# A change to a kernel

A Trainium2 kernel in raw Bass. Each change is traced through the code before it is run; then its result is given, and at the end why.

## The inputs

From the reference program:

~~~python
kernel_name = 'mk_seq_postln_d1_jaxref_r4_957358'
_drawn_inputs = setup_inputs
def setup_inputs(seed: int=0):
    np.random.seed(seed)
    _w = jnp.asarray
    def _L0_attn_setup():
        import jax, jax.numpy as jnp
        import numpy as np
        N_HEAD = 16
        def _rope_cos_sin(T, D):
            half = D // 2
            i = jnp.arange(half, dtype=jnp.float32)
            alpha = 1.0 / 10000.0 ** (2.0 * i / D)
            ang = jnp.arange(T, dtype=jnp.float32)[:, None] * alpha
            return (jnp.cos(ang), jnp.sin(ang))
        def _apply_rope(t, cos, sin):
            half = t.shape[-1] // 2
            xr, xi = (t[..., :half], t[..., half:])
            return jnp.concatenate([xr * cos - xi * sin, xr * sin + xi * cos], axis=-1)
        key = jax.random.key(seed)
        ks = jax.random.split(key, 5)
        B, T, C = (4, 512, 256)
        s = 0.02
        x = jax.random.normal(ks[0], (B, T, C), jnp.float32)
        wq = jax.random.normal(ks[1], (C, C), jnp.float32) * s
        wk = jax.random.normal(ks[2], (C, C), jnp.float32) * s
        wv = jax.random.normal(ks[3], (C, C), jnp.float32) * s
        wp = jax.random.normal(ks[4], (C, C), jnp.float32) * s
        zb = jnp.zeros((C,), jnp.float32)
        return {'x': x, 'wq': wq, 'bq': zb, 'wk': wk, 'bk': zb, 'wv': wv, 'bv': zb, 'wp': wp, 'bp': zb}
    _L0_attn_in = _L0_attn_setup()
    def _L0_ffn_setup():
        import jax, jax.numpy as jnp
        import numpy as np
        TOP_K = 8
        NUM_EXPERTS = 32
        HIDDEN = 256
        EXPERT_DIM = 128
        key = jax.random.key(seed)
        k1, k2, k3, k4 = jax.random.split(key, 4)
        hidden_states = jax.random.normal(k1, (1, 512, HIDDEN), dtype=jnp.float32)
        gate_w = jax.random.normal(k2, (NUM_EXPERTS, HIDDEN), dtype=jnp.float32) * 0.02
        gate_up_w = jax.random.normal(k3, (NUM_EXPERTS, 2 * EXPERT_DIM, HIDDEN), dtype=jnp.float32) * 0.02
        down_w = jax.random.normal(k4, (NUM_EXPERTS, HIDDEN, EXPERT_DIM), dtype=jnp.float32) * 0.02
        return {'hidden_states': hidden_states, 'gate_w': gate_w, 'gate_up_w': gate_up_w, 'down_w': down_w}
    _L0_ffn_in = _L0_ffn_setup()
    _d = {'L0_attn_x': _L0_attn_in['x'], 'L0_attn_wq': _L0_attn_in['wq'], 'L0_attn_bq': _L0_attn_in['bq'], 'L0_attn_wk': _L0_attn_in['wk'], 'L0_attn_bk': _L0_attn_in['bk'], 'L0_attn_wv': _L0_attn_in['wv'], 'L0_attn_bv': _L0_attn_in['bv'], 'L0_attn_wp': _L0_attn_in['wp'], 'L0_attn_bp': _L0_attn_in['bp'], 'L0_ffn_gate_w': _L0_ffn_in['gate_w'], 'L0_ffn_gate_up_w': _L0_ffn_in['gate_up_w'], 'L0_ffn_down_w': _L0_ffn_in['down_w']}
    _x0 = _d['L0_attn_x']
    _d['L0_attn_x'] = jax.random.normal(jax.random.fold_in(jax.random.key(seed), 1), (16, 512, 256), dtype=_x0.dtype)
    del _x0
    return _d
def setup_inputs(seed=0):
    import zlib
    import numpy as np
    out = dict(_drawn_inputs(seed))
    spreads = {'L0_attn_bq': (0.0, 0.8),
     'L0_attn_bk': (0.0, 0.8),
     'L0_attn_bv': (0.0, 0.1),
     'L0_attn_bp': (0.0, 0.1)}
    factors = {'L0_attn_wq': 8.0,
     'L0_attn_wk': 8.0,
     'L0_attn_wv': 4.666,
     'L0_ffn_gate_w': 8.0,
     'L0_ffn_gate_up_w': 8.0,
     'L0_ffn_down_w': 8.0}
    for name, (base, spread) in spreads.items():
        noise = np.random.default_rng([zlib.crc32(name.encode()), seed]).standard_normal(out[name].shape)
        drawn = base * np.exp(spread * noise) if base else spread * noise
        out[name] = jnp.asarray(drawn.astype(out[name].dtype))
    for name, factor in factors.items():
        out[name] = (out[name] * factor).astype(out[name].dtype)
    return out
~~~

## The kernel

This version passes the check below. Parts that the changes do not touch are left out, as marked.

~~~python
from contextlib import ExitStack
import numpy as np
import concourse.bass as bass
import concourse.mybir as mybir
F32 = mybir.dt.float32
BF16 = mybir.dt.bfloat16
F16 = mybir.dt.float16
I32 = mybir.dt.int32
ALU = mybir.AluOpType
ACT = mybir.ActivationFunctionType
AX = mybir.AxisListType
P = 128
B, T, C = 16, 512, 256
H, D = 16, 16
E, F, TOPK = 32, 128, 8
NT = T // P
NC = C // P
# ... lines 18 to 23 left out
DV = D + 1
# ... lines 25 to 50 left out
LE = STEPS // NQ
PLACES = [(4, 0), (4, 2), (5, 0), (5, 2), (6, 0), (6, 2), (7, 0), (7, 2), (0, 0), (0, 2), (1, 0)]
MSLOT = {at: m for m, at in enumerate(PLACES)}
# ... lines 54 to 94 stand in the diff
NXR = 20
def uses_before(n):
    return [k for k in range(n) if HOMES[k] == HOMES[n]]
GROUP_OF = [g for g in range(NG) for _ in range(NSLOT[g])]
def batch_group(b):
    return [g for g, (lo, hi) in enumerate(GROUPS) if lo <= b < hi][0]
def table_of(i):
    return [g for g, (lo, hi) in enumerate(GROUPS) if hi == i]
# ... lines 103 to 109 stand in the diff
def prep_step(i, e):
    if e % LE != PREP_K:
        return None
# ... lines 113 to 116 left out
def odd_plan():
    bank, at = {}, [0]
# ... lines 119 to 121 left out
    for kc in range(NC):
        take(0, "x", 0, kc)
# ... lines 124 to 131 left out
    for m, (k, place) in enumerate(PLACES):
        if k >= MHALF:
            take(0, "max", 1, m)
    for i in range(B + 2):
        for e in range(STEPS):
            g, k = e // LE, e % LE
            end, nxt = 1 <= i <= B, i <= B - 2
            for place in range(3):
                if place == 0 and e == SLOT_TABLE_OUT and table_of(i - 1):
                    take(i, "table", i - 1)
# ... lines 142 to 164 left out
            if prep_step(i, e):
                stage, p = prep_step(i, e)
                if p + E * stage in range(1, E + 1):
                    take(i, "gu", p + E * stage - 1)
                    take(i, "dn", p + E * stage - 1)
# ... lines 170 to 173 left out
def odd_bank(*job):
    return ODD_BANK[job]
def build(nc, x, wq, bq, wk, bk, wv, bv, wp, bp, gate_w, gate_up_w, down_w,
          cos_t, sin_t, ident_h, mask_h, route_h, zeros_h, out, NB=B):
    parts_dram = nc.dram_tensor("qk_parts", [B, 2, H * KS, T], BF16, kind="Internal").ap()
    att_dram = nc.dram_tensor("attention", [B, H, 2, D, T], F32, kind="Internal").ap()
    x1_dram = nc.dram_tensor("x1_scratch", [B, T, C], F32, kind="Internal").ap()
    rec_dram = nc.dram_tensor("reciprocals", [B, H, T], F32, kind="Internal").ap()
    xsort = [nc.dram_tensor(f"x_sorted{k}", [NROW[k], RW // 2], I32, kind="Internal").ap() for k in range(NG)]
    ysort = [nc.dram_tensor(f"y_sorted{k}", [NROW[k], C], I32, kind="Internal").ap() for k in range(NG)]
    with ExitStack() as ctx:
        def sb(name, shape, dt=F32):
            return ctx.enter_context(nc.sbuf_tensor(name, shape, dt))
        def sem(name):
            return ctx.enter_context(nc.semaphore(name))
        gu_hi = sb("gu_hi", [P, E, NC, 2, F], F16)
        gu_lo = sb("gu_lo", [P, E, NC, 2, F], F16)
        dn = sb("dn", [P, E, 2, C], F16)
        wqT = sb("wqT", [P, NC, C])
        wkT = sb("wkT", [P, NC, C])
        wvT = sb("wvT", [P, NC, C])
        wpT = sb("wpT", [P, NC, C])
        gateT = sb("gateT", [P, NC, E])
        cosT = sb("cosT", [P, T])
        sinT = sb("sinT", [P, T])
# ... lines 199 to 205 stand in the diff
        maskq = sb("maskq", [P, P], BF16)
        maskk = sb("maskk", [P, P], BF16)
        before = sb("before", [P, P], BF16)
        ones = sb("ones", [P, P], BF16)
        mgh = sb("mgh", [P, E])
        tiny = sb("tiny", [P, 48])
        tcol, st2 = [tiny[:, 0:6], tiny[:, 40:46]], tiny[:, 6:12]
        mv2, ve2, rs2 = tiny[:, 12:16].rearrange("p (r k) -> p r k", r=2), tiny[:, 16:18], tiny[:, 18:20]
# ... lines 214 to 219 stand in the diff
        base0 = [route[:, 2 + g * E:2 + (g + 1) * E] for g in range(NG)]
        stacks = sb("stacks", [P, 2, 3, 4, T], BF16)
        qs, ks = (stacks[:, n, :, :, :] for n in range(2))
        vx = sb("vx", [P, 2 * VW])
        pT = [sb("pT0", [P, 4, T]), sb("pT1", [P, 4, T - P])]
        work = sb("work", [P, 3 * T])
        xin = sb("xin", [P, NT, C])
        xTden = sb("xTden", [P, NC, T])
        ynum = sb("ynum", [P, NC, T])
        den = sb("den", [P, H * T // P])
        qf = sb("qf", [P, 2, T])
        pbuf = sb("pbuf", [P, 2, 3, T], BF16)
        yev = sb("yev", [P, T])
# ... lines 233 to 235 left out
        mrow = sb("mrow", [12, T], BF16)
        x1 = sb("x1", [P, NT, C])
        x1T = sb("x1T", [P, NC, T])
# ... lines 239 to 250 left out
        base = sb("base", [P, E])
        idx = sb("idx", [P, B, NT * TOPK], I32)
        cum = [eq[:, at:at + 16 + E] for at in (E * MB, E * MB + 16 + E)]
# ... lines 254 to 260 stand in the diff
        xhl = sb("xhl", [P, NT, RW], F16)
        xhl_words = xhl[:, :, :].rearrange("p t c -> p (t c)")
        xhl_w = xhl_words.bitcast(F32).rearrange("p (t c) -> p t c", t=NT)[:, :, C:C + E]
        xhl_rows = xhl_words.bitcast(I32).rearrange("p (t c) -> p t c", t=NT)
# ... lines 265 to 279 left out
        def row_views(dt, width):
            return [home.bitcast(dt)[:, k * 2 * width:(k + 1) * 2 * width].rearrange("p (m c) -> p m c", m=2)
                    for home, count in row_homes for k in range(count)]
        xnat = row_views(F16, RW)
        xw = [v[:, :, C:C + E] for v in row_views(F32, RW // 2)]
        xrows = row_views(I32, RW // 2)
        yg = stacks[:, :, :, :, :].rearrange("p n r h t -> p (n r h t)").bitcast(F32).rearrange("p (r k c) -> p r k c", r=NYG, k=TOPK)
        xT = pT[0][:, :, :].rearrange("p h t -> p (h t)").bitcast(F16).rearrange("p (r k t) -> p r k t", r=NXT, k=2 * NC)
        hf = vx[:, 0:2 * T].rearrange("p (r t) -> p r t", r=2)
        hh = vx[:, 2 * T:3 * T].bitcast(F16).rearrange("p (r t) -> p r t", r=2)
        hl = vx[:, 3 * T:4 * T].bitcast(F16).rearrange("p (r t) -> p r t", r=2)
        ysb = [home[:, k * 2 * C:(k + 1) * 2 * C].rearrange("p (m c) -> p m c", m=2)
               for home, count in ((work, 3), (yev, 1)) for k in range(count)]
# ... lines 293 to 297 left out
        ps = ctx.enter_context(nc.psum_tensor("ps", [P, 8, 512], F32))
# ... lines 299 to 324 left out
        s_tcomp = sem("s_tcomp"); s_ttr = sem("s_ttr"); s_tab = sem("s_tab")
        s_hi = sem("s_hi"); s_lo = sem("s_lo")
        s_xs = [sem(f"s_xs{k}") for k in range(NXR)]
        s_xt = sem("s_xt"); s_xe = sem("s_xe")
        s_g = sem("s_g"); s_u = sem("s_u"); s_d = sem("s_d")
        s_th = sem("s_th"); s_t1 = sem("s_t1"); s_t2 = sem("s_t2"); s_hh = sem("s_hh"); s_h = sem("s_h")
        s_yc = [sem(f"s_yc{k}") for k in range(NYR)]
        s_ys = [sem(f"s_ys{k}") for k in range(NYR)]
# ... lines 333 to 348 left out
        def wait(eng, s, value):
            if value > 0:
                eng.wait_ge(s, value)
        def has(i, lo, hi):
            return lo <= i <= hi
# ... lines 354 to 361 left out
        def products(e, n):
            return dn[:, e:e + n, :, :].rearrange("p e a c -> p e (a c)").bitcast(F32)
# ... lines 364 to 373 left out
        class Table:
            def __init__(self, eng, row, top):
                self.eng, self.row, self.top = eng, row, top
# ... lines 377 to 386 stand in the diff
                for k in range(count):
                    self.values[n + k] = self.eng.snap(self.regs[k], min_val=0, max_val=self.top[g])
            def __call__(self, n):
                if n not in self.values:
                    self.load(n)
# ... lines 392 to 394 left out
        def _(sp):
            def constants():
                for dst, src in ((cosT[:, :], cos_t), (sinT[:, :], sin_t)):
                    sp.dma_start(dst, src).then_inc(s_cst, 16)
                for dst, src in ((bqc, bq), (bkc, bk)):
                    for r in range(2):
                        sp.dma_start(dst[:, r:r + 1], src.rearrange("(h r j o) -> r h j o", h=H, r=2, o=1)[r]).then_inc(s_cst, 16)
                for kc in range(NC):
                    sp.dma_start(bvc[:, kc:kc + 1], bv.rearrange("(n p o) -> n p o", p=P, o=1)[kc]).then_inc(s_cst, 16)
                sp.dma_start(bias[:, :], bp.rearrange("(o c) -> o c", o=1).to_broadcast([P, C])).then_inc(s_cst, 16)
# ... lines 405 to 408 left out
            for n, src in enumerate((wq, wk)):
                for r in range(2):
                    sp.dma_start(x1T[:, n, r * C:(r + 1) * C],
                                 src.rearrange("(h r j) c -> r h j c", h=H, r=2)[r]).then_inc(s_wnat, 16)
# ... lines 413 to 418 left out
            for g in range(NG):
                sp.dma_start(xsort[g][E * RS[g]:E * RS[g] + BLK, :].rearrange("(a b) c -> a (b c)", a=16),
                             zeros_h.rearrange("(a b) c -> a (b c)", a=16)).then_inc(s_tail, 16)
            def load_stack(m):
# ... lines 423 to 426 left out
                for n, dst in enumerate((qs, ks)):
                    sp.dma_start(dst[0:KS, r, :, :],
# ... lines 429 to 444 left out
            def reciprocals_in(b):
# ... lines 446 to 449 left out
                for c in range(NC):
                    src = rec_dram[b][8 * c:8 * c + 8, :].rearrange("h (o t) -> h o t", o=1).to_broadcast([8, D, T])
                    sp.dma_start(xTden[:, c, :], src).then_inc(s_yd, 16)
            def numerators_in(b):
                wait(sp, s_rot, 4 * min(b + 3, NB))
                wait(sp, s_prj, 2 * b)
                for c in range(NC):
                    sp.dma_start(ynum[:, c, :], att_dram[b][8 * c:8 * c + 8, 0]).then_inc(s_yd, 16)
            def write_parts(b, n):
                runs = (((0, 3, 0), (3, 2, 0), (5, 1, 0)), ((0, 3, 0), (3, 2, 1), (5, 1, 2)))[n]
                wait(sp, s_pp, 2 * b + n + 1)
                dst = parts_dram[b, n].rearrange("(p r a) t -> r p a t", r=2, a=6)
                for half in range(2):
                    for at, count, part in runs:
                        src = parts(b, n)[:, half, part:part + count, :] if n == 0 else \
                            parts(b, n)[:, half, part:part + 1, :].to_broadcast([P, count, T])
# ... lines 466 to 478 stand in the diff
                if n >= 2 * S:
                    return
                g = GROUP_OF[n // 2]
                if n == 2 * SLOT0[g]:
                    wait(sp, s_scat, 512 * GROUPS[g][1])
                    wait(sp, s_tail, 16 * (NG + E * (g + 1)))
# ... lines 485 to 488 left out
                if n == LATER:
                    wait(sp, s_x1s, 16 * NB)
                    wait(sp, s_x1t, 2 * NB)
                    wait(sp, s_lo, NB)
                    wait(sp, s_prj, 2 * NB)
# ... lines 494 to 505 stand in the diff
                    wait(sp, s_x1s, 16 * NB)
                    wait(sp, s_rcb, 1)
# ... lines 508 to 525 left out
            def tails(i, e):
                at = i * STEPS + e
                for g, (lo, hi) in enumerate(GROUPS):
                    if 0 <= at - (hi + 1) * STEPS - SLOT_TAILS < E:
                        clear_tail(g, at - (hi + 1) * STEPS - SLOT_TAILS)
# ... lines 531 to 551 left out
            for k in range(NK):
# ... lines 553 to 561 left out
                for q in TILES_AT.get(k, ()):
# ... lines 563 to 574 left out
        def _(pool):
# ... lines 576 to 578 left out
            def rsqrt(b):
                wait(pool, s_ln1, LN * b + LN)
                nc.gpsimd.tensor_scalar(ve[:, :], mv[:, :, 1], 1.0, EPS, ALU.mult, ALU.add).then_inc(s_ve, 1)
# ... lines 582 to 586 left out
            def scatter(b, t):
# ... lines 588 to 592 left out
                for k in range(TOPK):
                    at = idx[:, b, t * TOPK + k:t * TOPK + k + 1]
                    pool.indirect_dma_start(xsort[g][:, :], bass.IndirectOffsetOnAxis(ap=at, axis=0),
                                            xhl_rows[:, t, :], None).then_inc(s_scat, 16)
            def gather(q):
                b, t, r = q // NT, q % NT, q % NYG
                g = batch_group(b)
                if q == 0:
                    for k in range(NYR):
# ... lines 602 to 608 stand in the diff
                    pool.indirect_dma_start(yg[:, r, k, :].bitcast(I32), None, ysort[g][:, :],
                                            bass.IndirectOffsetOnAxis(ap=at, axis=0)).then_inc(s_yg[r], 16)
            def last_rsqrt(b):
# ... lines 612 to 646 left out
        def _(pe):
# ... lines 648 to 671 left out
            def prepare(stage, e):
# ... lines 673 to 682 left out
                if stage == 1 and e in (2, 3):
# ... lines 684 to 689 left out
                    src = (mxd, rwide)[e - 2]
# ... lines 691 to 693 left out
            def p1_transpose(b, kc):
                wait(pe, s_xin, 16 * (b + 1))
                k = odd.take(s_xT, 2 * b + kc + 1, "x", b, kc)
                xpose4(k, lambda n: xin[:, n, kc * P:(kc + 1) * P]).then_inc(s_p1t, 1)
# ... lines 698 to 754 left out
            def project(b, v):
# ... lines 756 to 758 left out
                for m in range(2):
                    t = 2 * v + m
                    mmul(ps[:, k, m * C:(m + 1) * C], ones[0:65, :], biasp[0:65, :], start=True, stop=False)
                    for kc in range(NC):
                        last = mmul(ps[:, k, m * C:(m + 1) * C], ynum[:, kc, t * P:(t + 1) * P], wpT[:, kc, :],
                                    start=False, stop=(kc == NC - 1))
                last.then_inc(s_prj, 1)
            def x1_transpose(b, kc):
                wait(pe, s_x1, NT * (b + 1))
                k = odd.take(s_x1T, 2 * b + kc + 1, "x1", b, kc)
                xpose4(k, lambda n: x1[:, n, kc * P:(kc + 1) * P]).then_inc(s_x1t, 1)
            def router(b):
                wait(pe, s_x1T, 2 * b + 2)
                k = odd.take(s_rt, RT * b + 1, "router", b)
                for t in range(NT):
                    for kc in range(NC):
                        last = mmul(ps[:, k, t * E:(t + 1) * E], x1T[:, kc, t * P:(t + 1) * P], gateT[:, kc, :],
                                    start=(kc == 0), stop=(kc == NC - 1))
                last.then_inc(s_gt, 1)
            def rank(b):
# ... lines 779 to 781 left out
                for n in range(NT + 1):
                    src = mk[:, NT - n:2 * NT + 1 - n, :].rearrange("p t e -> p (t e)")
                    last = mmul(o, (ones if n else before)[:, :], src, start=(n == 0), stop=(n == NT))
                last.then_inc(s_rank, 1)
            def table_transpose(g):
                wait(pe, s_tcomp, TB[g + 1])
                k = odd.take(s_tab, g + 1, "table", GROUPS[g][1])
                for part in range(TPARTS[g]):
                    last = nc.tensor.transpose(ps[0:3, k, part * P:(part + 1) * P], tcol[part][:, 0:3], ident[:, :])
                last.then_inc(s_ttr, 1)
            def hilo(o, w_hi, w_lo, x_hi, x_lo):
                n = len(w_hi)
                for k in range(n):
                    mmul(o, w_hi[k], x_hi[k], start=k == 0, stop=False)
                    mmul(o, w_hi[k], x_lo[k], start=False, stop=False)
                    last = mmul(o, w_lo[k], x_hi[k], start=False, stop=k == n - 1)
                return last
            expert = Table(pe, 0, [E - 1] * NG)
            def block_turn(n):
# ... lines 801 to 814 stand in the diff
                bank, used, done = ((BANK_G, s_t1, s_g), (BANK_U, s_t2, s_u))[m]
                k = bank[s % 2]
                if s == 0 and m == 0:
                    pe.wait_ge(s_exp, 64 * NB)
                    pe.wait_ge(s_dlo, E // 2)
                    pe.wait_ge(s_slo, E)
                wait(pe, used, s - 1)
                if s == 1 and m == 1:
# ... lines 823 to 840 stand in the diff
                elif n == 2 * TWO_Y:
                    wait(pe, *odd.last[k])
# ... lines 843 to 852 stand in the diff
                last.then_inc(s_d, 1)
            def odd_job(i, e, place):
                end, nxt = has(i, 1, NB), has(i, 0, NB - 2)
# ... lines 856 to 881 left out
            for kc in range(NC):
                p1_transpose(0, kc)
# ... lines 884 to 890 left out
            for kc in range(NC):
                last = mmul(ps[:, BANK_PV, 0:C], x1[:, 2 + kc, 0:P], wpT[:, kc, :], start=(kc == 0), stop=(kc == NC - 1))
# ... lines 893 to 933 left out
        def _(act):
            def actv(o, i, f, **k):
                return nc.scalar.activation(o, i, f, **k)
            for n, dst in enumerate((wqT, wkT, wvT, wpT)):
                act.wait_ge(s_wT, n + 1)
                actv(dst[:, :, :].rearrange("p a b -> p (a b)"), ps[:, n, :], ACT.Copy).then_inc(s_wev, 1)
            act.wait_ge(s_wT, 5)
            actv(gateT[:, :, :].rearrange("p a b -> p (a b)"), ps[:, 4, 0:2 * E], ACT.Copy).then_inc(s_wev, 1)
            def scale_rows(stage, e):
                n = e + E * stage - 1
                if 0 <= n < E:
                    act.wait_ge(s_sv, 3 * n + 3)
                    for m in range(2):
                        actv(rows_gu(n % 2)[:, m, :], rows_gu(n % 2)[:, m, :], ACT.Copy,
                             scale=rcp[:, n % 2, m:m + 1]).then_inc(s_scl, 1)
            def prepare(stage, e):
                n = e + E * stage - 1
                if 0 <= n < E:
                    act.wait_ge(s_str, n + 1)
                    actv(gu_hi[:, n].rearrange("p a b f -> p (a b f)"), ps[:, odd_bank("gu", n), :], ACT.Copy).then_inc(s_shi, 1)
                    act.wait_ge(s_dtr, n + 1)
                    act.wait_ge(s_mm, n + 1)
                    actv(products(n, 1)[:, 0, :], ps[:, odd_bank("dn", n), 0:C], ACT.Copy, scale=mm[:, n:n + 1]).then_inc(s_dev, 1)
                    if n >= 2:
                        act.wait_ge(s_dm, n - 1)
                    actv(sizes(n % 2), ps[:, odd_bank("dn", n), 0:C], ACT.Abs, scale=mm[:, n:n + 1]).then_inc(s_dev, 1)
                    if n + 2 < E:
                        load_rows(act, n + 2)
                if stage == 1 and e == 3:
                    act.wait_ge(s_fin, 2)
                    actv(rinvb, ps[:, odd_bank("fin", 1), 0:C], ACT.Copy).then_inc(s_rb, 1)
                n = e - 5
                if stage == 1 and 0 <= n < E // 2:
                    act.wait_ge(s_dsc, n + 1)
                    actv(dn[:, 2 * n:2 * n + 2, 0, :], scaled(n % 2), ACT.Copy).then_inc(s_dhi, 1)
            def x_out(b, kc):
# ... lines 970 to 972 left out
                wait(act, s_p1t, 2 * b + kc + 1)
                actv(xTden[:, kc, :], ps[:, odd_bank("x", b, kc), :], ACT.Copy).then_inc(s_xT, 1)
            def x1_out(b, kc):
# ... lines 976 to 979 left out
                wait(act, s_x1t, 2 * b + kc + 1)
                actv(x1T[:, kc, :], ps[:, odd_bank("x1", b, kc), :], ACT.Copy).then_inc(s_x1T, 1)
# ... lines 982 to 984 left out
            def max_out(at):
# ... lines 986 to 989 left out
                actv(mrow[:, :], ps[0:12, odd_bank("turn", at), :].bitcast(BF16)[:, 0:T], ACT.Copy).then_inc(s_mr, 1)
# ... lines 991 to 999 left out
            def values(b, v):
# ... lines 1001 to 1003 left out
                dst = vx[:, at:at + 2 * H * DV].rearrange("p (m h d) -> p m h d", m=2, h=H)
                actv(dst[:, :, :, 0:D], ps[:, odd_bank("v", b, v), :].rearrange("p (m h d) -> p m h d", m=2, h=H),
                     ACT.Copy).then_inc(s_vx, 1)
            def ln_norm(b):
                wait(act, s_nb, b + 1)
                for t in range(NT):
                    actv(x1[:, t, :], x1[:, t, :], ACT.Identity, bias=nb[:, t:t + 1], scale=rs[:, t:t + 1]).then_inc(s_x1, 1)
            def exp(i, g, k, a):
                s, h = k // 2, 2 * (k % 2) + a
                n = T - s * P
                wait(act, s_st, 64 * i + 16 * g + 2 * k + a + 1)
                wait(act, s_pv, 4 * NQ * i + 4 * g + s - 1)
                actv(pT[s % 2][:, h, 0:n], ps[:, st_bank(NQ * i + g, k, a), 0:n], ACT.Exp,
                     scale=float(1.0 / np.sqrt(np.float32(D)))).then_inc(s_exp, 1)
# ... lines 1018 to 1028 left out
            expert = Table(act, 0, [E - 1] * NG)
            def block_copy(n):
                if n >= 2 * S:
# ... lines 1032 to 1034 left out
                wait(act, s_xt, n + 1)
                wait(act, s_u, (n - NXT) // 2 + 1)
                actv(xT[:, n % NXT, :, :].rearrange("p k t -> p (k t)"), ps[:, BANK_X[n % 2], :].bitcast(F16), ACT.Copy).then_inc(s_xe, 1)
# ... lines 1038 to 1046 stand in the diff
                actv(hh[:, s % 2, :], hf[:, s % 2, :], ACT.Copy).then_inc(s_hh, 1)
            def rows_copy(n):
                if y_on_vector(n):
                    return
                wait(act, s_d, n + 1)
# ... lines 1052 to 1061 stand in the diff
                for n in range(2):
                    part_copy(0, n, part)
            act.wait_ge(s_ones, 2)
# ... lines 1065 to 1099 left out
            for k in range(S + LAG):
# ... lines 1101 to 1122 left out
        def _(dve):
# ... lines 1124 to 1136 left out
            for kc in range(NC):
                V.tensor_copy(x1[:, 2 + kc, 0:P], bvc[:, kc:kc + 1].to_broadcast([P, P])).then_inc(s_set, 1)
            dve.wait_ge(s_set, N_SET)
            def measure(stage, e):
                if stage == 0:
# ... lines 1142 to 1151 left out
                    V.scalar_tensor_tensor(out=mm[:, e:e + 1], in0=mgu[:, e, 0:1], scalar=4.0, in1=mgu[:, e, 1:2],
                                           op0=ALU.mult, op1=ALU.mult).then_inc(s_mm, 1)
            def lower_weights(stage, e):
                n = e + E * stage - 1
                if 0 <= n < E:
                    dve.wait_ge(s_shi, n + 1)
                    V.tensor_tensor(gu_lo[:, n].rearrange("p a b f -> p (a b f)"), ps[:, odd_bank("gu", n), :],
                                    gu_hi[:, n].rearrange("p a b f -> p (a b f)"), ALU.subtract).then_inc(s_slo, 1)
            def prepare(stage, e):
# ... lines 1161 to 1166 left out
                if stage == 1 and e == 2:
# ... lines 1168 to 1175 left out
                    V.tensor_copy(rwide.rearrange("p (m f) -> p m f", m=NC), along(rinv[:, :], P)).then_inc(s_mid, 1)
                    V.tensor_scalar(mgh[:, :], mgu[:, :, 0], 0.5, None, ALU.mult).then_inc(s_mid, 1)
                n = e - 4
                if stage == 1 and 0 <= n < E // 2:
                    dve.wait_ge(s_rb, 1)
                    if n == 0:
                        V.reciprocal(rcb[:, :], rinvb).then_inc(s_rcb, 1)
                    if n >= 2:
                        dve.wait_ge(s_dlo, n - 1)
                    V.tensor_tensor(scaled(n % 2), products(2 * n, 2), under(rinvb, 2), ALU.mult).then_inc(s_dsc, 1)
# ... lines 1186 to 1190 left out
            def rope(b, n, half):
# ... lines 1192 to 1197 left out
                bias = (bqc, bkc)[n]
                wait(dve, s_p1q, 4 * b + 2 * n + half + 1)
                for dst, tab_ in ((rotated(b, n)[:, half, :], cosT), (ynum[:, 1 - half, :], sinT)):
                    V.scalar_tensor_tensor(out=dst, in0=ps[:, odd_bank("qk", b, n, half), :], scalar=bias[:, half:half + 1], in1=tab_[:, :],
                                           op0=ALU.add, op1=ALU.mult).then_inc(s_rope, 1)
# ... lines 1203 to 1237 left out
            def router_in(b):
                wait(dve, s_gt, b + 1)
                V.tensor_copy(lg[:, :, :], ps[:, odd_bank("router", b), 0:NT * E].rearrange("p (t e) -> p t e", t=NT)).then_inc(s_rt, 1)
# ... lines 1241 to 1256 left out
            def rank_in(b):
                wait(dve, s_rank, b + 1)
                wait(dve, s_tcomp, TB[len([1 for lo, hi in GROUPS if hi <= b])])
# ... lines 1260 to 1263 left out
                V.tensor_tensor(val[:, :, :], val[:, :, :], msk, ALU.mult).then_inc(s_val, 1)
# ... lines 1265 to 1271 left out
            def router_weights(b):
# ... lines 1273 to 1278 left out
                step(V.tensor_tensor(le[:, :, :], le[:, :, :], msk, ALU.mult))
# ... lines 1280 to 1282 left out
                step(V.tensor_tensor(xhl_w, le[:, :, :], along(sm[:, :], E), ALU.mult))
            def block_table(g, part):
# ... lines 1285 to 1289 left out
                if part == 0:
                    b = GROUPS[g][1] - 1
# ... lines 1292 to 1299 left out
                elif part == 1:
                    for k in range(5):
                        src, dst = cum[k % 2], cum[1 - k % 2]
                        step(V.tensor_tensor(dst[:, 16:], src[:, 16:], src[:, 16 - 2 ** k:16 + E - 2 ** k], ALU.add))
                elif part - 2 < TPARTS[g]:
# ... lines 1305 to 1307 left out
                    step(V.tensor_tensor(cum[0][:, 16:], ind, nbk, ALU.mult))
                    step(V.tensor_reduce(col[:, 4:5], cum[0][:, 16:], axis=AX.X, op=ALU.add))
                    step(V.tensor_tensor(col[:, 5:6], jcol[part - 2], col[:, 4:5], ALU.subtract))
                    step(V.tensor_scalar(col[:, 4:5], col[:, 3:4], float(RS[g]), None, ALU.mult))
                    step(V.scalar_tensor_tensor(out=col[:, 2:3], in0=col[:, 5:6], scalar=float(BLK), in1=col[:, 4:5],
                                                op0=ALU.mult, op1=ALU.add))
                    step(V.tensor_scalar(col[:, 1:2], col[:, 2:3], float(E * RS[g]), None, ALU.min))
                    step(V.tensor_scalar(col[:, 0:1], col[:, 3:4], float(E - 1), None, ALU.min))
                    if part - 1 == TPARTS[g]:
                        step(V.tensor_scalar(ztab[0:1, g, :], base[0:1, :], -1.0, None, ALU.add))
# ... lines 1318 to 1324 stand in the diff
                    wait(dve, s_xr, 16 * (b + 1))
                part = x1[:, 2 * v:2 * v + 2, :].rearrange("p n c -> p (n c)")
                V.tensor_tensor(part, part, ps[:, odd_bank("project", b, v), :], ALU.add).then_inc(s_ln1, 1)
            def ln_stats(b, v):
                tiles = range(2 * v, 2 * v + 2)
                wait(dve, s_ln1, LN * b + 2)
                for t in tiles:
                    V.bn_stats(st[:, t, :], x1[:, t, :]).then_inc(s_ln1, 1)
                wait(dve, s_ln1, LN * b + 4 * v + 4)
                for t in tiles:
                    V.bn_aggr(mv[:, t, :], st[:, t, :]).then_inc(s_ln1, 1)
            def mean_column(b):
                wait(dve, s_rs1, b + 1)
                wait(dve, s_x1, NT * b)
                V.scalar_tensor_tensor(out=nb[:, :], in0=mv[:, :, 0], scalar=-1.0, in1=rs[:, :],
                                       op0=ALU.mult, op1=ALU.mult).then_inc(s_nb, 1)
            def lower_rows(b):
# ... lines 1342 to 1348 stand in the diff
                wait(dve, s_u, s + 1)
                wait(dve, s_t1, s + 1)
                V.scalar_tensor_tensor(out=hf[:, s % 2, :], in0=hf[:, s % 2, :], scalar=0.125, in1=ps[:, BANK_U[s % 2], :],
                                       op0=ALU.mult, op1=ALU.mult).then_inc(s_t2, 1)
            def lower(s):
                wait(dve, s_hh, s + 1)
                wait(dve, s_d, 2 * (s - 1))
                V.tensor_tensor(hl[:, s % 2, :], hf[:, s % 2, :], hh[:, s % 2, :], ALU.subtract).then_inc(s_h, 1)
            expert = Table(dve, 0, [E - 1] * NG)
            def rows_copy(n):
                if not y_on_vector(n):
                    return
                wait(dve, s_d, n + 1)
# ... lines 1362 to 1371 stand in the diff
                if q == 0:
                    wait(dve, s_scat, 512 * NB)
                wait(dve, s_yg[q % NYG], 16 * TOPK * (q // NYG + 1))
                V.tensor_tensor(rows[:, 0:4, :], rows[:, 0:4, :], rows[:, 4:8, :], ALU.add).then_inc(s_cmb, 1)
                wait(dve, s_cmb, at + 1)
                V.tensor_tensor(rows[:, 0:2, :], rows[:, 0:2, :], rows[:, 2:4, :], ALU.add).then_inc(s_cmb, 1)
                wait(dve, s_cmb, at + 2)
                wait(dve, s_os[q % (2 * NT)], 16 * (q // (2 * NT)))
                V.tensor_tensor(a, rows[:, 0, :], rows[:, 1, :], ALU.add).then_inc(s_cmb, 1)
                wait(dve, s_cmb, at + 3)
                V.tensor_tensor(a, a, rcb[:, :], ALU.mult).then_inc(s_cmb, 1)
# ... lines 1383 to 1395 left out
            def last_norm(q):
                a, r = fin[q % (2 * NT)], q % (2 * NT)
                wait(dve, s_rs2, q // NT + 1)
                V.tensor_scalar(a, a, lmv[:, r, 0:1], lrs[:, r:r + 1], ALU.subtract, ALU.mult).then_inc(s_nrm, 1)
# ... lines 1400 to 1402 left out
            def divide(b, c):
                wait(dve, s_yd, 64 * (b + 1))
                V.tensor_tensor(ynum[:, c, :], ynum[:, c, :], xTden[:, c, :], ALU.mult).then_inc(s_yn, 1)
            def split_bias():
# ... lines 1407 to 1409 left out
                V.tensor_copy(part[0], bias[:, :]).then_inc(s_bias, 1)
                dve.wait_ge(s_bias, 3)
                V.tensor_copy(biasp[0:1, :], part[0][0:1, :]).then_inc(s_bias, 1)
                V.tensor_tensor(bias[:, :], bias[:, :], part[0], ALU.subtract).then_inc(s_bias, 1)
                dve.wait_ge(s_bias, 5)
                V.tensor_copy(part[1], bias[:, :]).then_inc(s_bias, 1)
                dve.wait_ge(s_bias, 6)
                V.tensor_copy(biasp[32:33, :], part[1][32:33, :]).then_inc(s_bias, 1)
                V.tensor_tensor(bias[:, :], bias[:, :], part[1], ALU.subtract).then_inc(s_bias, 1)
                dve.wait_ge(s_bias, 8)
                V.tensor_copy(biasp[64:65, :], bias[64:65, :]).then_inc(s_bias, 1)
# ... lines 1421 to 1451 left out
            V.tensor_tensor(bias[:, :], bias[:, :], ps[:, BANK_PV, 0:C], ALU.add).then_inc(s_bias, 1)
# ... lines 1453 to 1526 left out
def tables():
# ... lines 1528 to 1530 left out
    rows = np.tile(ang.T, (H, 1))
# ... lines 1532 to 1553 left out
~~~

## The check

Each version is built for the chip and then run in the instruction-level simulator with its race detector on. The run must end, and the outputs must be finite and agree with the reference within bounds. A version can fail by a data race, a semaphore race, a deadlock, NaN or inf, wrong values, a read of memory that it has not written, or a refusal by the build. The simulator fills memory that was never written with NaN and refuses most reads of bytes that still belong to an earlier tile. The race detector takes semaphore waits and drains, with what follows from them, as order. Queue order serves between TensorE's matmuls and transposes, except in the row-tile case below; on another engine it does not order a compute instruction's write after an earlier compute instruction's read, whatever the distance. It also counts as data races, when nothing orders them, two engines on one PSUM bank and 32-partition quadrant, reads included; two matmuls from different row tiles of one tiling mode into one bank and quadrant; and two Pool instructions in which different Q7 cores both read or both write the same 16 partitions, the cores being counted from each operand's start partition. A wait on an engine's compute instruction covers its earlier compute instructions. Most reads of SBUF or PSUM bytes last written under another tensor's name are refused, padding included.

## Change 1, to the kernel above

~~~diff
--- before.py
+++ after.py
@@ -54,41 +54,42 @@
 MHALF = 4
 SPLIT, TURN, ROWS_K = (1, 2), (3, 2), 4
 PREP_K = 2
-BLK = 256
-GROUPS = ((0, 7), (7, 12), (12, 15), (15, 16))
+BLK, PAIR = 128, 256
+GROUPS = ((0, 5), (5, 10), (10, 14), (14, 16))
 NG = len(GROUPS)
 GMAX = max(hi - lo for lo, hi in GROUPS)
 RS = [(hi - lo) * T + BLK for lo, hi in GROUPS]
 NDUMMY = 32
 NROW = [E * rs + NDUMMY * BLK for rs in RS]
 MB = GMAX * T // BLK
-NSLOT = [((hi - lo) * T * TOPK // BLK + E) // 2 for lo, hi in GROUPS]
+NSLOT = [((hi - lo) * T * TOPK // BLK + E) // 4 for lo, hi in GROUPS]
 SLOT0 = [sum(NSLOT[:g]) for g in range(NG + 1)]
 S = SLOT0[-1]
 LAG = 2
 TWO_Y = 2 * STEPS
 RW = 2 * C + 2 * E
-TILES = [(SLOT0[g + 1] + 8, SLOT0[g + 2] + 7) for g in range(NG - 1)] + [(S + 8, S + 12)]
-NK = TILES[-1][1]
 NXT = 4
 NYR = 4
 NYG = 3
-NREG = 8
+NREG, NTAIL = 16, 8
 RT = 11
 VT = 7
 WT = 4
-TPARTS = [-(-2 * n // P) for n in NSLOT]
+TPARTS = [-(-4 * n // P) for n in NSLOT]
 TB = [0]
 for parts in TPARTS:
     TB.append(TB[-1] + 13 + 9 * parts)
 def plan():
-    tiles_at = {}
-    for (lo, hi), (first, last) in zip(GROUPS, TILES):
-        tiles = list(range(lo * NT, hi * NT))
-        for k, q in enumerate(tiles):
-            tiles_at.setdefault(first + k * (last - first) // len(tiles), []).append(q)
+    tiles_at, at = {}, 0
+    for g, (lo, hi) in enumerate(GROUPS):
+        at = max(at, 10 * (SLOT0[g + 1] + 8))
+        for q in range(lo * NT, hi * NT):
+            tiles_at.setdefault(at // 10, []).append(q)
+            at += TILE_PACE
     return tiles_at
+TILE_PACE = 21
 TILES_AT = plan()
+FIRST_SUM, NK = min(TILES_AT), max(TILES_AT) + 1
 LATER = 2 * (SLOT0[1] - 12)
 EARLY_HOMES, LATE_HOMES = list(range(14)), list(range(10, 20))
 HOMES = [EARLY_HOMES[n % 14] if n < LATER else LATE_HOMES[(n - LATER) % 10] for n in range(2 * S)]
@@ -103,7 +104,7 @@
 def y_bank(n):
     return (6, 7)[n % 2] if n // 2 >= TWO_Y else 7
 def y_on_vector(n):
-    return n % 2 == 1 and n // 2 + LAG < TILES[0][0]
+    return n % 2 == 1 and n // 2 + LAG < FIRST_SUM
 def max_group(i, e):
     n = NQ * i + e // LE + (2 if e % LE >= MHALF else 1)
     return n if n < NQ * B else None
@@ -199,7 +200,6 @@
         bqc = sb("bqc", [P, 2])
         bkc = sb("bkc", [P, 2])
         bvc = sb("bvc", [P, NC])
-        bias = sb("bias", [P, C])
         ident = sb("ident", [P, P])
         identb = sb("identb", [P, P], BF16)
         identh = sb("identh", [P, P], F16)
@@ -214,6 +214,7 @@
         sm, ve, rs, rinv, rc = tiny[:, 20:24], tiny[:, 24:28], tiny[:, 28:32], tiny[:, 32:34], tiny[:, 34:36]
         nb = tiny[:, 36:40]
         rcb = sb("rcb", [P, C])
+        bias = rcb
         mhalf = sb("mhalf", [P, NT])
         route = sb("route", [P, 2 + NG * E + MB])
         jcol, m256 = [route[:, k:k + 1] for k in range(2)], route[:, 2 + NG * E:2 + NG * E + MB]
@@ -254,7 +255,7 @@
         nbk = eq[:, E * MB + 2 * (16 + E):E * MB + 2 * (16 + E) + E]
         cnt = lg2[:, 0, :]
         ind = lg2[:, 1, :]
-        tab = sb("tab", [3, 2 * S], I32)
+        tab = sb("tab", [3, 4 * S], I32)
         ztab = sb("ztab", [1, NG, E], I32)
         spare = sb("spare", [P, RW])
         biasp = spare[:, :].bitcast(BF16)[:, 0:C]
@@ -377,10 +378,10 @@
                 self.regs = [eng.alloc_register(f"block_{row}_{k}") for k in range(NREG)]
                 self.values = {}
             def load(self, n):
-                g = GROUP_OF[n // 2]
-                n -= (n - 2 * SLOT0[g]) % NREG
-                j = n - 2 * SLOT0[g]
-                count = min(NREG, 2 * NSLOT[g] - j)
+                g = GROUP_OF[n // 4]
+                n -= (n - 4 * SLOT0[g]) % NREG
+                j = n - 4 * SLOT0[g]
+                count = min(NREG, 4 * NSLOT[g] - j)
                 if j == 0:
                     wait(self.eng, s_tab, g + 1)
                 self.eng.load(self.regs[0:count], tab[self.row:self.row + 1, n:n + count])
@@ -466,13 +467,13 @@
                         sp.dma_start(dst[half][:, at:at + count, :], src).then_inc(s_qkw, 16)
             x_row = Table(sp, 1, [E * rs for rs in RS])
             y_row = Table(sp, 2, [n - BLK for n in NROW])
-            tail_regs = [sp.alloc_register(f"tail_{k}") for k in range(NREG)]
+            tail_regs = [sp.alloc_register(f"tail_{k}") for k in range(NTAIL)]
             def clear_tail(g, e):
                 if e == 0:
                     wait(sp, s_tab, g + 1)
-                if e % NREG == 0:
-                    sp.load(tail_regs, ztab[0:1, g, e:e + NREG])
-                row = sp.snap(tail_regs[e % NREG], min_val=0, max_val=NROW[g] - BLK)
+                if e % NTAIL == 0:
+                    sp.load(tail_regs, ztab[0:1, g, e:e + NTAIL])
+                row = sp.snap(tail_regs[e % NTAIL], min_val=0, max_val=NROW[g] - BLK)
                 sp.dma_start(xsort[g][bass.ds(row, BLK), :].rearrange("(a b) c -> a (b c)", a=16),
                              zeros_h.rearrange("(a b) c -> a (b c)", a=16)).then_inc(s_tail, 16)
             def block_in(n):
@@ -494,12 +495,13 @@
                     wait(sp, s_yn, 2 * NB)
                 for k in uses_before(n)[-1:]:
                     wait(sp, s_yc[k % NYR], 2 * (k // NYR + 1))
-                src = xsort[g][bass.ds(x_row(n), BLK), :].rearrange("(p m) c -> p m c", m=2)
-                sp.dma_start(xrows[HOMES[n]], src).then_inc(s_xs[HOMES[n]], 16)
+                for m in range(2):
+                    sp.dma_start(xrows[HOMES[n]][:, m, :], xsort[g][bass.ds(x_row(2 * n + m), BLK), :]).then_inc(s_xs[HOMES[n]], 16)
             def block_out(n):
                 wait(sp, s_yc[n % NYR], 2 * (n // NYR + 1))
-                dst = ysort[GROUP_OF[n // 2]][bass.ds(y_row(n), BLK), :].rearrange("(p m) c -> p m c", m=2)
-                sp.dma_start(dst, ysb[n % NYR].bitcast(I32)).then_inc(s_ys[n % NYR], 16)
+                for m in range(2):
+                    dst = ysort[GROUP_OF[n // 2]][bass.ds(y_row(2 * n + m), BLK), :]
+                    sp.dma_start(dst, ysb[n % NYR][:, m, :].bitcast(I32)).then_inc(s_ys[n % NYR], 16)
             def sum_rows(q):
                 b, t = q // NT, q % NT
                 if q == 0:
@@ -602,7 +604,7 @@
                         wait(pool, s_yc[k], 2 * (2 * SLOT0[1] // NYR))
                 if q == GROUPS[g][0] * NT:
                     for k in range(NYR):
-                        wait(pool, s_ys[k], 16 * (2 * SLOT0[g + 1] // NYR))
+                        wait(pool, s_ys[k], 32 * (2 * SLOT0[g + 1] // NYR))
                 wait(pool, s_cmb, 7 * (q - NYG) + 3)
                 for k in range(TOPK):
                     at = idx[:, b, t * TOPK + k:t * TOPK + k + 1]
@@ -801,14 +803,14 @@
                 if n >= 2 * S:
                     return
                 k = BANK_X[n % 2]
-                wait(pe, s_xs[HOMES[n]], 16 * (len(uses_before(n)) + 1))
+                wait(pe, s_xs[HOMES[n]], 32 * (len(uses_before(n)) + 1))
                 if n < 2:
                     wait(pe, *odd.last[k])
                 wait(pe, s_xe, n - 1)
                 o = ps[:, k, :].bitcast(F16)
                 for c in range(2 * NC):
                     for m in range(2):
-                        last = nc.tensor.transpose(o[:, c * BLK + m * P:c * BLK + (m + 1) * P],
+                        last = nc.tensor.transpose(o[:, c * PAIR + m * P:c * PAIR + (m + 1) * P],
                                                    xnat[HOMES[n]][:, m, c * P:(c + 1) * P], identh[:, :])
                 last.then_inc(s_xt, 1)
             def gate_or_up(s, m):
@@ -823,18 +825,20 @@
                     wait(pe, *last_in_3)
                 for a in range(2):
                     n = 2 * s + a
-                    e, r = expert(n), n % NXT
+                    r = n % NXT
                     if m == 0:
                         wait(pe, s_xe, n + 1)
-                    def weights(w, kc):
-                        return w[:, bass.ds(e, 1), kc, m, :].rearrange("p o f -> p (o f)")
-                    last = hilo(ps[:, k, a * BLK:(a + 1) * BLK],
-                                [weights(gu_hi, kc) for kc in range(NC)], [weights(gu_lo, kc) for kc in range(NC)],
-                                [xT[:, r, kc, :] for kc in range(NC)], [xT[:, r, NC + kc, :] for kc in range(NC)])
+                    for b in range(2):
+                        e, rows = expert(2 * n + b), slice(b * BLK, (b + 1) * BLK)
+                        def weights(w, kc):
+                            return w[:, bass.ds(e, 1), kc, m, :].rearrange("p o f -> p (o f)")
+                        last = hilo(ps[:, k, a * PAIR + b * BLK:a * PAIR + (b + 1) * BLK],
+                                    [weights(gu_hi, kc) for kc in range(NC)], [weights(gu_lo, kc) for kc in range(NC)],
+                                    [xT[:, r, kc, rows] for kc in range(NC)], [xT[:, r, NC + kc, rows] for kc in range(NC)])
                 last.then_inc(done, 1)
             def down(s, a):
                 n, r = 2 * s + a, s % 2
-                e, k = expert(n), y_bank(n)
+                k = y_bank(n)
                 wait(pe, s_h, s + 1)
                 if n == 0:
                     wait(pe, s_yv, NQ * NB)
@@ -843,10 +847,11 @@
                 else:
                     last_in_bank = n - 1 if s < TWO_Y else n - 2
                     wait(pe, s_yc[last_in_bank % NYR], 2 * (last_in_bank // NYR + 1))
-                d_hi, d_lo = (dn[:, bass.ds(e, 1), p, :].rearrange("p o c -> p (o c)") for p in range(2))
                 for m in range(2):
+                    e = expert(2 * n + m)
+                    d_hi, d_lo = (dn[:, bass.ds(e, 1), p, :].rearrange("p o c -> p (o c)") for p in range(2))
                     o = ps[:, k, m * C:(m + 1) * C]
-                    h_hi, h_lo = (h[:, r, a * BLK + m * P:a * BLK + (m + 1) * P] for h in (hh, hl))
+                    h_hi, h_lo = (h[:, r, a * PAIR + m * P:a * PAIR + (m + 1) * P] for h in (hh, hl))
                     mmul(o, h_hi, d_hi, start=True, stop=False)
                     mmul(o, h_hi, d_lo, start=False, stop=False)
                     last = mmul(o, h_lo, d_hi, start=False, stop=True)
@@ -1038,9 +1043,9 @@
             def tanh(s):
                 wait(act, s_g, s + 1)
                 wait(act, s_h, s - 1)
-                for a in range(2):
+                for a in range(4):
                     actv(hf[:, s % 2, a * BLK:(a + 1) * BLK], ps[:, BANK_G[s % 2], a * BLK:(a + 1) * BLK], ACT.Tanh,
-                         scale=mgh[:, bass.ds(expert(2 * s + a), 1)]).then_inc(s_th, 1)
+                         scale=mgh[:, bass.ds(expert(4 * s + a), 1)]).then_inc(s_th, 1)
             def upper(s):
                 wait(act, s_t2, s + 1)
                 wait(act, s_d, 2 * (s - 1))
@@ -1052,10 +1057,10 @@
                 if n < NYR:
                     wait(act, s_yw, 64 * NB)
                 else:
-                    wait(act, s_ys[n % NYR], 16 * (n // NYR))
+                    wait(act, s_ys[n % NYR], 32 * (n // NYR))
                 for m in range(2):
                     actv(ysb[n % NYR][:, m, :], ps[:, y_bank(n), m * C:(m + 1) * C], ACT.Copy,
-                         scale=xw[HOMES[n]][:, m, bass.ds(expert(n), 1)]).then_inc(s_yc[n % NYR], 1)
+                         scale=xw[HOMES[n]][:, m, bass.ds(expert(2 * n + m), 1)]).then_inc(s_yc[n % NYR], 1)
             for kc in range(NC):
                 x_out(0, kc)
             for part in range(2):
@@ -1318,7 +1323,7 @@
                         step(V.tensor_copy(base[:, :], base0[min(g + 1, NG - 1)]))
             def table_out(g):
                 wait(dve, s_ttr, g + 1)
-                V.tensor_copy(tab[:, 2 * SLOT0[g]:2 * SLOT0[g + 1]], ps[0:3, odd_bank("table", GROUPS[g][1]), 0:2 * NSLOT[g]]).then_inc(s_tab, 1)
+                V.tensor_copy(tab[:, 4 * SLOT0[g]:4 * SLOT0[g + 1]], ps[0:3, odd_bank("table", GROUPS[g][1]), 0:4 * NSLOT[g]]).then_inc(s_tab, 1)
             def ln_add(b, v):
                 wait(dve, s_prj, 2 * b + v + 1)
                 if v == 0:
@@ -1342,7 +1347,7 @@
                 wait(dve, s_hi, b + 1)
                 V.tensor_tensor(xhl[:, :, C:2 * C], x1[:, :, :], xhl[:, :, 0:C], ALU.subtract).then_inc(s_lo, 1)
             def gated(s):
-                wait(dve, s_th, 2 * s + 2)
+                wait(dve, s_th, 4 * s + 4)
                 V.scalar_tensor_tensor(out=hf[:, s % 2, :], in0=hf[:, s % 2, :], scalar=1.0, in1=ps[:, BANK_G[s % 2], :],
                                        op0=ALU.add, op1=ALU.mult).then_inc(s_t1, 1)
             def times_up(s):
@@ -1362,10 +1367,10 @@
                 if n < NYR:
                     wait(dve, s_yw, 64 * NB)
                 else:
-                    wait(dve, s_ys[n % NYR], 16 * (n // NYR))
+                    wait(dve, s_ys[n % NYR], 32 * (n // NYR))
                 for m in range(2):
                     V.tensor_scalar(ysb[n % NYR][:, m, :], ps[:, y_bank(n), m * C:(m + 1) * C],
-                                    xw[HOMES[n]][:, m, bass.ds(expert(n), 1)], None, ALU.mult).then_inc(s_yc[n % NYR], 1)
+                                    xw[HOMES[n]][:, m, bass.ds(expert(2 * n + m), 1)], None, ALU.mult).then_inc(s_yc[n % NYR], 1)
             def total(q):
                 a, at, r = fin[q % (2 * NT)], 7 * q, q % 2
                 rows = yg[:, q % NYG, :, :]
~~~

### Trace

1. The diff, in order.
- Constants: BLK 128 with PAIR 256; new GROUPS; NSLOT divides by 4; a new tile plan with TILE_PACE and FIRST_SUM; NREG 16, NTAIL 8; larger TPARTS.
- `y_on_vector` uses FIRST_SUM.
- `bias` becomes an alias of `rcb`.
- `tab` has 4*S columns.
- `Table.load` counts four blocks per slot; `clear_tail` uses NTAIL.
- `block_in` and `block_out` issue two DMAs per pair; `s_xs` and `s_ys` waits use 32.
- PE transposes use PAIR; gate, up and down choose an expert per 128 rows.
- `tanh` makes four activations; `gated` waits for 4s+4.
- The row copies take their scale by half; `table_out` copies 4*NSLOT columns.

2. Counts. Group lengths are 5, 5, 4 and 2. NSLOT is (160+32)/4=48, 48, (128+32)/4=40 and (64+32)/4=24. SLOT0 is 0, 48, 96, 136, 160, so S=160. Tables hold 192, 192, 160 and 96 entries, and TPARTS is 2, 2, 2, 1. Two parts fit the two views of `tcol`. A transpose ends at PSUM column 256 of 512, and `table_out` reads at most 192 columns.

3. Does dummy space suffice? Group 0 has 160 full-block equivalents and 192 entries, so at most 32 are dummies. `NROW` adds 32*BLK rows, and the last dummy begins at NROW-BLK, the limit of `y_row`. The read row is clipped to `E * RS[g]`, where one block of zeros lies.

4. Does the row layout agree end to end? Previously partition p held rows 2p and 2p+1. Now half m, partition p, holds row p of block 2n+m. The transpose puts it at `c * PAIR + m * P`. `xT` has 4096 fp16 elements, which gives 4 x 4 x 256. Gate and up read columns b*128 to b*128+127 with expert 2n+b. They write a*256+b*128 of one 512-column bank. `down` reads a*256+m*128 with expert 2n+m and writes column m*256. `block_out` stores half m at `y_row(2 * n + m)`. The layout agrees for n=0, for n=97 (entries 194 and 195, group 1), and for n=319 (entries 638 and 639).

5. Is `hf` scaled correctly? `tanh(s)` covers four 128-column pieces with experts 4s to 4s+3. This matches 2(2s+a)+b. Four increments per slot make 4s+4 exact.

6. Can a semaphore wait pass early? A use of an `s_xs` home gives 2*16. The wait is 32 times all uses, and the next use of the home is gated by `s_yc`. The same holds for `s_ys`: the copy of n+4 waits for 32*(n//4+1) before its own output can be issued. The gather waits 32*24, 32*48, 32*68 and 32*80; 96, 192, 272 and 320 divided by 4 give these. Only full counts are used, as the Trainium skill's DMA page requires ("Why a DMA increments its semaphore by 16 and not by 1").

7. Does the `bias` alias race? The last printed read of bias increments `s_bias` in `split_bias`. `V.reciprocal(rcb[:, :], rinvb)` runs after `s_rb`, which ACT raises after `s_fin`. PE's final work reads `rwide`, made by DVE in stage 1. A wait on that later DVE instruction covers the earlier bias read. PE's exact wait is left out. The projections read `biasp`, which `split_bias` fills, and stage 1 starts much later, so no printed line shows a clash.

8. Tile plan by hand. Group 0: at=560, tiles from k=56, pointer 980 at the end. Group 1: max(980, 1040)=1040, ending at 1460. Group 2: max(1460, 1440)=1460, 16 tiles, ending at 1796. Group 3: from 1796, last tile at 1943, so k=194 and NK=195. Every start is at least SLOT0[g+1]+8, after that group's last copies at +LAG. No gather depends on a later block there.

9. Register loads: 192, 192, 160 and 96 are multiples of 16, so each load stays in its group. SP now has 16+16+8 base registers and snapshots. The Trainium skill does not state a register limit, so this stays a small build risk. Column counts for `eq` (E*20+96+32=768, against 576) depend on a declaration that is left out.

10. What does the smaller SLOT0[1] do to HOMES? LATER was 2*(72-12)=120 and is now 2*(48-12)=72. Before: block 120 took home 10, last used by block 108, a gap of 12. Home 11 had 109 then 121, and block 124 was the first on home 14. The steady late gap is 10 and the early gap is 14, so no gap was below 10.
Now: 72 takes home 10, last used by 66, because 66%14=10. Block 73 takes 11 after 67, 74 takes 12 after 68, and 75 takes 13 after 69. The gap has dropped to 6.

11. Does this close a cycle? `block_in(72)` executes `wait(sp, s_yc[k % NYR], 2 * (k // NYR + 1))` with k=66, so it needs s_yc[2] >= 34. Block 66 is copied by ACT, being even, at step 33+LAG=35. That copy waits for `s_ys[2]` of block 62, which SP issues in `block_out(62)`, one slot group behind. SP is in order. If `block_in` runs eight blocks ahead, 72 is met at step 32, before the output of 62 at step 33. SP then waits for a copy that waits for SP.

12. A shorter look-ahead does not clearly escape. With four `xT` slots, two slots' worth, PE's transpose of 72 belongs around step 35 at the latest, before gate(36). The copy of 66 and possibly down(33) belong near the same step. `block_turn(72)` waits for `s_xs`, hence for yc(66), hence for down(33) on the same PE queue. On ACT, `block_copy(72)` waits for `s_xt` and must not precede `rows_copy(66)`. With the former gap of 10 or 12 these orders were all harmless. With 6, each must fall the right way. The loop bodies that give the order are left out.

13. Weighing. Data layout, counters and table sizes close. The remaining dangers are the home reuse at 72 to 75, which would be a hang on every schedule, and a register or capacity refusal. The printed lines show the reuse distance falling from at least 10 to 6 across in-order queues with LAG 2, without proving the cycle. The forecast leans to a deadlock at block 72. If the version passes, the riskiest access is the load of home 10 for block 72, kept correct by the `s_yc` wait.

Verdict before the run: it deadlocks (chance of passing: 44 in 100).

### Result

The version deadlocked.

~~~text
DeadlockException: Deadlock detected!
simulate(): machine quiescent with 5 timeline(s) still parked — deadlock:
  Core 0: ACT waits for PE, PE waits for SP, SP waits for ACT.
  Core 0: ACT is stuck at I-69733 (EventSemaphore, just before kernel.py:941): s_xt (Sem207) is 72 and must be >= 73. PE I-33073 (Matmult, kernel.py:813) would add 1, but comes 8 instructions after I-33065, where PE is stuck; 247 more instructions would add to it.
  Core 0: PE is stuck at I-33065 (EventSemaphore, just before kernel.py:813): s_xs10 (Sem197) is 160 and must be >= 192. SP I-3692 (DMACopy, kernel.py:499) would add 16, but comes 3 instructions after I-3655, where SP is stuck; 49 more instructions would add to it.
  Core 0: SP is stuck at I-3655 (TensorLoad, kernel.py:387): s_yc2 (Sem219) is 32 and must be >= 34. ACT I-69768 (Activation, kernel.py:941) would add 1, but comes 15 instructions after I-69733, where ACT is stuck; 127 more instructions would add to it.
  Core 0: PL is stuck at I-13520 (EventSemaphore, just after kernel.py:597): s_yc0 (Sem217) is 34 and must be >= 48. ACT I-69848 (Activation, kernel.py:941) would add 1, but comes 37 instructions after I-69733, where ACT is stuck; 125 more instructions would add to it.
  Core 0: DVE is stuck at I-83806 (EventSemaphore, just before kernel.py:1361): s_hh (Sem215) is 34 and must be >= 35. ACT I-69737 (Activation, kernel.py:941) would add 1, but comes 3 instructions after I-69733, where ACT is stuck; 125 more instructions would add to it.
~~~

## Trying a fix

Steps 10 to 12 found this cycle: ACT wants `s_xt` 73 for block 72, PE `s_xs10` 192 for its load, SP `s_yc2` 34 for ACT's copy of block 66. The repair tried here restores the reuse distance where `LATER` changes home lists.

~~~diff
--- before.py
+++ after.py
@@ -91,5 +91,5 @@
 TILES_AT = plan()
 FIRST_SUM, NK = min(TILES_AT), max(TILES_AT) + 1
-LATER = 2 * (SLOT0[1] - 12)
+LATER = 2 * (SLOT0[1] - 9)
 EARLY_HOMES, LATE_HOMES = list(range(14)), list(range(10, 20))
 HOMES = [EARLY_HOMES[n % 14] if n < LATER else LATE_HOMES[(n - LATER) % 10] for n in range(2 * S)]
~~~

`LATER` becomes 78. Blocks 78 to 81 take homes 10 to 13 after blocks 66 to 69, a gap of 12 as in the passing kernel; the steady late gap stays 10. Homes 0 to 9 end with block 77, still inside the 96 blocks whose copies the first gather awaits. The waits at `LATER` only come later. What remains is a fault in the new tile plan or sums, not yet reached by the failed run. Chance of passing: 77 in 100.

The patched version passed the check.

The run confirms that the patched version ends with accepted values in the simulator; it was not run on a chip. It cures the fault: the switch again keeps 12 blocks between uses of homes 10 to 13. It gives up only an earlier switch, since homes 14 to 19 now start at block 82, not 76. The 9 suits this `SLOT0[1]`; new `GROUPS` need a recount. That homes 0 to 9 matter to the gather rests on left-out lines.

## Why change 1 failed

Where ACT makes a home's previous row copy, that copy must precede, in ACT's order, the transpose copy of the home's next block. The rule follows from the waits of `block_in`, `block_turn` and `block_copy` on in-order queues. Before the change group 0 had 72 slots, so `LATER` was 120 and the switch itself kept a safe distance. A chip would hang too: the waits are in the program, and the Trainium skill's page on hangs names unsatisfiable waits as a cause.

The trace in hindsight. The forecast was right. Step 10 decided it, and its gap of 6 holds. Step 12 then named the reported cycle, including ACT's `block_copy(72)` ahead of `rows_copy(66)`, but as a possibility, because the loop bodies are left out.

Step 11 was a guess: its conditional cycle runs through ACT's wait on `s_ys` of block 62 and an assumed eight-block look-ahead. The message shows ACT at `s_xt` instead.

The result settles the register and capacity doubts of step 9, since the program was built. The `bias` alias of step 7 rested partly on left-out lines; the patched version keeps it and passes the race detector.

To carry over. When a change shrinks a constant that sets where a buffer rotation switches, recompute the reuse distance at the switch itself, not only in each steady state, and compare it with how far each in-order queue takes new blocks before finishing old ones.
